# A change to a kernel

A Trainium2 kernel in raw Bass. Each change is traced through the code before it is run; then its result is given, and at the end why.

## The inputs

From the reference program:

~~~python
kernel_name = 'mk_vit_tower_d1_tok_img512_r4_83a207'
~~~

The reference program's inputs, by name, type and shape:

~~~text
x: float32 [64, 3, 112, 112]
L0_tok_W_patch: float32 [768, 128]
L0_tok_b_patch: float32 [128]
L0_tok_pos_embed: float32 [1, 49, 128]
L0_tok_W_coord: float32 [128, 8]
L0_tok_b_coord: float32 [8]
L0_tok_W_spinor: float32 [128, 4]
L0_tok_b_spinor: float32 [4]
L0_tok_W_embed: float32 [8, 128]
L0_tok_b_embed: float32 [128]
L0_tok_ln_gamma: float32 [128]
L0_tok_ln_beta: float32 [128]
L0_tok_W_out: float32 [128, 128]
L0_tok_b_out: float32 [128]
L0_attn_Lambda_re: float32 [128, 64]
L0_attn_Lambda_im: float32 [128, 64]
L0_attn_P: float32 [128, 64, 2]
L0_attn_B: float32 [128, 64, 2]
L0_attn_C: float32 [128, 64, 2]
L0_attn_D: float32 [128]
L0_attn_log_step: float32 [128]
L0_ffn_gate_w: float32 [8, 128]
L0_ffn_gate_b: float32 [8]
L0_ffn_sw1: float32 [2, 512, 128]
L0_ffn_sb1: float32 [2, 512]
L0_ffn_sw2: float32 [2, 128, 512]
L0_ffn_sb2: float32 [2, 128]
L0_ffn_rw1: float32 [8, 512, 128]
L0_ffn_rb1: float32 [8, 512]
L0_ffn_rw2: float32 [8, 128, 512]
L0_ffn_rb2: float32 [8, 128]
~~~

## The kernel

This version passes the check below. Parts that the changes do not touch are left out, as marked.

~~~python
from contextlib import ExitStack
import concourse.bass as bass
from concourse import mybir
F32 = mybir.dt.float32
F32R = mybir.dt.float32r
ALU = mybir.AluOpType
ACT = mybir.ActivationFunctionType
AX = mybir.AxisListType
B, C, IMG, P = 64, 3, 112, 16
NH = IMG // P
L = NH * NH
D = 128
DC, DS = 8, 4
N = 64
F = 512
FO = F // 128
NS, E = 2, 8
NX = NS + E
T = B * L
PAIR = 2 * L
NPAIR = B // 2
GP = 4
GT = GP * PAIR
NG = T // GT
TILES = 4
TI = B // TILES
TR = TI * NH
HR = TR // 2
KT = C * 2
HP = D // 2
CH = HP // TILES
CONV_H = 16
LN_EPS = 1e-5
KIND = 8
V_BPATCH, V_GAMMA, V_BETA, V_RB2 = 0, 1, 2, 3
V_SB2 = V_RB2 + E
V_B1 = V_SB2 + NS
NV = V_B1 + NX * FO
def tower(nc, x, W_patch, b_patch, pos_embed, W_coord, b_coord, W_spinor, b_spinor, W_embed, b_embed,
# ... lines 40 to 42 left out
    with ctx:
        base = (nc.sbuf_base + 31) // 32 * 32
        end = {}
        def place(name, shape, region, dt=F32):
            size = 4
            for n in shape[1:]:
                size *= n
            at = end[region]
            end[region] = (at + size + 31) // 32 * 32
            return nc.alloc_sbuf_tensor_at(name, shape, dt, offset=at)
        def region(name, start, size):
            end[name] = start
            return start + size
        def sem(name):
            return ctx.enter_context(nc.semaphore(name))
        at = base
        SA, SB_, SC, SH = 4 * F * NX * 4, PAIR * D * 4, 2 * NX * F * 4, NPAIR * D * 4
# ... lines 60 to 65 left out
        Xc = [place(f"Xc{c}", [TR, P * IMG], "a") for c in range(C)]
        Xr = [place(f"Xr{c}", [TR, NH, P, P], "a") for c in range(C)]
        patchT = place("patchT", [128, KT, NH, TR], "a")
# ... lines 69 to 75 left out
        wcT = place("wcT", [DC, D], "su")
        we = place("we", [DC, D], "su")
        bccol = place("bccol", [DC, 1], "su")
# ... lines 79 to 86 left out
        kk = place("kk", [L, D, KIND], "a")
# ... lines 88 to 96 left out
        Tt = place("Tt", [PAIR, PAIR, D], "b")
# ... lines 98 to 109 left out
        VR = place("VR", [128, HP, 2 * KIND], "b1")
        VQ = place("VQ", [128, HP, 2 * KIND], "b1")
        bT = place("bT", [128, CH, L], "b1")
        dT = place("dT", [128, CH, L], "b1")
        end["kt"] = end["b1"]
        kt = place("kt", [L, 12, D], "kt")
        RT = place("RT", [128, CH, L], "b1")
        QT = place("QT", [128, CH, L], "b1")
# ... lines 118 to 147 left out
        s2 = place("s2", [128, HP], "k")
# ... lines 149 to 165 left out
        kpad = nc.dram_tensor("kpad", [2 * L, D], F32).ap()
        cwd = nc.dram_tensor("cwd", [E, T], F32).ap()
        bank = [ctx.enter_context(nc.psum_tensor(f"bank{i}", [128, 512], F32)) for i in range(8)]
        ld_par, ld_tok, ld_vec = sem("ld_par"), sem("ld_tok"), sem("ld_vec")
        ld_x = [sem(f"ld_x{c}") for c in range(C)]
# ... lines 171 to 173 left out
        lsrep_ready, par_T, ls_T, vec_T = sem("lsrep_ready"), sem("par_T"), sem("ls_T"), sem("vec_T")
        wcT_ready, wce_T, tok_const, s2_ready = sem("wcT_ready"), sem("wce_T"), sem("tok_const"), sem("s2_ready")
        zero_ready, v_zeroed, pool_const = sem("zero_ready"), sem("v_zeroed"), sem("pool_const")
        bias_ready = sem("bias_ready")
        b_ready, sq_ready, rec_ready, r_ready, q_ready = (sem(n) for n in ("b_ready", "sq_ready", "rec_ready", "r_ready", "q_ready"))
        cauchy_done, kk_ready, at_ready, k_T, k_ready = (sem(n) for n in ("cauchy_done", "kk_ready", "at_ready", "k_T", "k_ready"))
        tp_done = [sem(f"tp_done{i}") for i in range(2)]
        tp_copied = [sem(f"tp_copied{i}") for i in range(2)]
        x_sorted = [sem(f"x_sorted{c}") for c in range(C)]
        proj_done, xT_ready, a_done, mani_read, xtok_ready, xtok_used, xn_ready = (
            [sem(f"{n}{i}") for i in range(2)] for n in
            ("proj_done", "xT_ready", "a_done", "mani_read", "xtok_ready", "xtok_used", "xn_ready"))
        xnT_done, xnT_ready, wout_done, h_ready, u_ready = (
            [sem(f"{n}{i}") for i in range(2)] for n in
            ("xnT_done", "xnT_ready", "wout_done", "h_ready", "u_ready"))
        stats_ready, rstd_ready = ([sem(f"{n}{i}") for i in range(2)] for n in ("stats_ready", "rstd_ready"))
        w_T, w_hi, w_lo = sem("w_T"), sem("w_hi"), sem("w_lo")
        conv_done, conv_read = sem("conv_done"), sem("conv_read")
# ... lines 192 to 196 left out
        def weights(i, w1, w2):
            return w1[:, i, :] if i < NX else w2[:, i - NX, :, :].rearrange("p o d -> p (o d)")
        def pairs(k, half):
            return bass.ds(2 * GP * k + GP * half, GP)
        @block.sync
        def _(sp_):
            def load_x(k, c):
                src = x[bass.ds(TI * k, TI), c].rearrange("b (p i) w -> b p (i w)", p=NH)
                sp_.dma_start(Xc[c][:, :], src).then_inc(ld_x[c], 16)
            for c in range(C):
                load_x(0, c)
# ... lines 208 to 210 left out
            with sp_.Fori(1, TILES) as k:
                for c in range(C):
                    sp_.wait_ge(x_sorted[c], k)
                    load_x(k, c)
            sp_.wait_ge(bias_ready, 1)
            sp_.wait_ge(st_zero, 16)
            for dst, src in ((raw1[:, 0:NS * FO, :], sw1), (raw1[:, NS * FO:NX * FO, :], rw1)):
                sp_.dma_start(dst, src.rearrange("e (o p) d -> p (e o) d", p=128)).then_inc(ld_raw, 16)
            for dst, src in ((raw2[:, 0:NS, :], sw2), (raw2[:, NS:NX, :], rw2)):
                sp_.dma_start(dst, src.rearrange("e d f -> d e f")).then_inc(ld_raw, 16)
            sp_.wait_ge(st_zero, 16)
            def zero_block(b):
                dst = Tt[(1 - b) * L:(2 - b) * L, b * L:(b + 1) * L, :].rearrange("m l h -> m (l h)")
                sp_.dma_start(dst, kpad[L:2 * L, :].rearrange("l h -> (l h)").unsqueeze(0).broadcast_to([L, L * D])).then_inc(ld_toep, 16)
            zero_block(1)
            sp_.wait_ge(k_T, 1)
# ... lines 227 to 230 left out
            for b in range(2):
                src = bass.AP(kpad.tensor, (L - 1) * D, [[D, L], [-D, L], [1, D]])
                sp_.dma_start(Tt[b * L:(b + 1) * L, b * L:(b + 1) * L, :], src).then_inc(ld_toep, 16)
            sp_.wait_ge(cwT_ready, 1)
            for blk in range(2):
                for q in range(16):
                    dst = cwd[:, (blk * 16 + q) * PAIR:(blk * 16 + q + 1) * PAIR]
                    sp_.dma_start(dst, cwT[q * E:(q + 1) * E, blk, :]).then_inc(st_cw, 16)
            sp_.wait_ge(st_cw, 32 * 16)
            def load_cw(c, e):
                src = cwd[e:e + 1, bass.ds(GT * c, GT)].broadcast_to([128, GT])
                sp_.dma_start(cwb[:, e, :], src).then_inc(ld_cw[e], 16)
            def store(c):
                sp_.wait_ge(out_ready, c + 1)
                dst = out.rearrange("b l d -> (b l) d")[bass.ds(GT * c, GT), :].rearrange("(p i) d -> i p d", p=GP)
                sp_.dma_start(dst, osb[:, :, :]).then_inc(st_out, 16)
            for e in range(E):
                load_cw(0, e)
# ... lines 249 to 257 left out
        def _(pool):
# ... lines 259 to 268 left out
            def inv_std(i, n):
                nc.gpsimd.tensor_tensor(rstd[i][:, 0:n], mv[i][:, 0:n, 1], eps[:, 0:n], ALU.add)
                pool.drain()
                return nc.gpsimd.tensor_tensor(rstd[i][:, 0:n], rstd[i][:, 0:n], mhalf[:, 0:n], ALU.pow)
            for k in range(TILES + 1):
                if k < TILES:
                    pool.wait_ge(rec_ready, k + 1)
                    pool.wait_ge(cauchy_done, k)
                    nc.gpsimd.tensor_tensor(QT[:, :, :], dT[:, :, :], bT[:, :, :], ALU.mult).then_inc(q_ready, 1)
                if k >= 1:
                    pool.wait_ge(stats_ready[1], k)
# ... lines 280 to 298 left out
        def _(act):
            def load(dst, src, s):
                act.dma_start(dst, src).then_inc(s, 16)
            load(ident[:, :], c_ident, ld_par)
            load(lsraw[:, :], log_step.rearrange("(a b) -> a b", b=2), ld_par)
            for dst, src in ((praw, P_), (braw, B_), (craw, C_)):
                load(dst[:, :, :], src.rearrange("(a b) n t -> a (b n) t", b=2), ld_par)
            for dst, src in ((lre, Lambda_re), (lim, Lambda_im)):
                load(dst[:, :], src.rearrange("(a b) n -> a (b n)", b=2), ld_par)
            load(tan2[:, :], c_tan[0:1, :].broadcast_to([128, L]), ld_par)
            load(tcol[:, :], c_tan[1, :].unsqueeze(1), ld_par)
            load(dft[:, :], c_dft, ld_par)
            def rows(v):
                return v.unsqueeze(0)
# ... lines 313 to 318 left out
            load(gwrow[:, :], gate_w, ld_vec)
            load(we[:, :], W_embed, ld_vec)
            load(bccol[:, :], b_coord.unsqueeze(1), ld_vec)
            load(Wp[:, :, :], W_patch.rearrange("(t p) d -> p t d", p=128), ld_tok)
            load(wsp[:, :], W_spinor, ld_tok)
            load(wout[:, :], W_out, ld_tok)
            load(brow[:, 0, :], rows(b_embed), ld_tok)
            load(brow[:, 1, :], rows(b_out), ld_tok)
            load(bsp[:, :], rows(b_spinor).broadcast_to([PAIR, DS]), ld_tok)
            load(gbb[:, :], rows(gate_b).broadcast_to([PAIR, E]), ld_tok)
            act.wait_ge(ls_T, 1)
            nc.scalar.activation(s2[:, :], bank[4][:, 0:HP], ACT.Exp, scale=-1.0).then_inc(s2_ready, 1)
            def copy_patches(k):
                for t in range(KT):
                    for i, (lo, hi) in enumerate(((0, 4), (4, NH))):
                        act.wait_ge(tp_done[i], KT * k + t + 1)
                        nc.scalar.copy(patchT[:, t, lo:hi, :].rearrange("p w r -> p (w r)"),
                                       bank[i][:, 0:(hi - lo) * TR]).then_inc(tp_copied[i], 1)
            def sort_pixels(k):
                for c in range(C):
                    act.wait_ge(ld_x[c], 16 * (k + 1))
                    nc.scalar.copy(Xr[c][:, :, :, :].rearrange("r w i j -> r i w j"),
                                   Xc[c][:, :].rearrange("r (i w j) -> r i w j", i=P, w=NH)).then_inc(x_sorted[c], 1)
            def back(k):
                for half in range(2):
                    act.wait_ge(xnT_done[half], k + 1)
                    nc.scalar.activation(xnT[half][:, :], bank[7 - half][:, 0:GT], ACT.Identity, scale=vcol[:, V_GAMMA:V_GAMMA + 1],
                                         bias=vcol[:, V_BETA:V_BETA + 1]).then_inc(xnT_ready[half], 1)
            def back_out(k):
                for half in range(2):
                    act.wait_ge(wout_done[half], k + 1)
                    nc.scalar.copy(h[:, pairs(k, half), :].rearrange("p g d -> p (g d)"), bank[4 + half][0:PAIR, :]).then_inc(h_ready[half], 1)
            def tile(k, first, more):
                if more:
                    sort_pixels(k + 1)
                act.wait_ge(b_ready, k + 1)
                nc.scalar.activation(dT[:, :, :], bT[:, :, :], ACT.Square).then_inc(sq_ready, 1)
                if not first:
                    back(k - 1)
                    back_out(k - 1)
                for half in range(2):
                    act.wait_ge(a_done[half], k + 1)
                    nc.scalar.copy(xtok[half][:, :, :].rearrange("p g d -> p (g d)"), bank[6 - 4 * half][0:PAIR, :]).then_inc(xtok_ready[half], 1)
                act.wait_ge(cauchy_done, k + 1)
                nc.scalar.copy(kk[:, bass.ds(2 * CH * k, 2 * CH), :].rearrange("p c v -> p (c v)"),
                               bank[3][0:L, 0:2 * CH * KIND]).then_inc(kk_ready, 1)
                if more:
                    copy_patches(k + 1)
            sort_pixels(0)
            copy_patches(0)
            act.wait_ge(tok_const, 1)
            tile(0, True, True)
            with act.Fori(1, TILES - 1) as k:
                tile(k, False, True)
            tile(TILES - 1, False, False)
            def high_weights(lo, hi):
                for i in range(lo, hi):
                    act.wait_ge(w_T, i + 1)
                    nc.scalar.copy(weights(i, w1h, w2h), bank[i % 3][:, :]).then_inc(w_hi, 1)
            high_weights(0, 3)
            back(TILES - 1)
            high_weights(3, 5)
            back_out(TILES - 1)
            act.wait_ge(k_T, 1)
            nc.scalar.copy(ksb[:, :], bank[3][0:L, 384:512]).then_inc(k_ready, 1)
            high_weights(5, NX)
            act.wait_ge(u_ready[0], TILES)
            act.wait_ge(u_ready[1], TILES)
            high_weights(NX, 2 * NX)
            def norm(j):
                act.wait_ge(rstd2, j + 1)
                if j >= 2:
                    act.wait_ge(y_T, j - 1)
                for g in range(GP):
                    last = nc.scalar.activation(yt[j % 2][:, g, :], h[:, j * GP + g, :], ACT.Identity,
                                                scale=rstd[j % 2][:, g:g + 1], bias=shift[j % 2][:, g:g + 1])
                last.then_inc(y_ready, 1)
            def high_y(j):
                act.wait_ge(y_T, j + 1)
                nc.scalar.copy(yh[:, j * GT:(j + 1) * GT], bank[4 + j % 4][:, 0:GT]).then_inc(yh_ready, 1)
            norm(0)
            for j in range(1, NG):
                norm(j)
                high_y(j - 1)
            high_y(NG - 1)
            act.wait_ge(lg_ready, 1)
            nc.scalar.activation(pr[:, :, :], lg[:, :, :], ACT.Exp).then_inc(exp_ready, 1)
            def chunk(c, first):
                for e in range(NX):
                    for o in range(FO):
                        act.wait_ge(up_done, FO * NX * c + FO * e + o + 1)
                        if o == 0 and not (first and e < 2):
                            act.wait_ge(split_done, 2 * (NX * c + e - 1))
                        nc.scalar.activation(gf[e % 2][:, o, :], bank[o][:, 0:GT], ACT.Gelu,
                                             bias=vcol[:, V_B1 + FO * e + o:V_B1 + FO * e + o + 1]).then_inc(act_done, 1)
# ... lines 414 to 417 left out
        def _(dve):
            V = nc.vector
            dve.wait_ge(ld_par, 16 * 10)
            V.tensor_copy(lsrep[:, :, :], lsraw[:, :].unsqueeze(2).broadcast_to([HP, 2, N])).then_inc(lsrep_ready, 1)
            dve.wait_ge(par_T, 1)
            V.tensor_copy(par[:, :, :].rearrange("p a b -> p (a b)"), bank[3][:, :])
# ... lines 424 to 448 left out
            V.tensor_copy(gwT[:, :], bank[5][:, 256:256 + E])
            V.tensor_copy(gwh[:, :], bank[5][:, 256:256 + E]).then_inc(wcT_ready, 1)
            dve.drain()
            V.tensor_tensor(gwl[:, :], gwT[:, :], gwh[:, :].bitcast(F32), ALU.subtract)
            V.tensor_scalar(posb[:, :], bank[5][:, 64:64 + L], vcol[:, V_BPATCH:V_BPATCH + 1], None, ALU.add)
            V.tensor_tensor(sb2s[:, :], vcol[:, V_SB2:V_SB2 + 1], vcol[:, V_SB2 + 1:V_SB2 + 2], ALU.add)
            dve.wait_ge(wce_T, 1)
            dve.wait_ge(ld_tok, 16 * 7)
            V.tensor_copy(wce[:, :], bank[6][:, 0:D])
            V.memset(ones[:, :].bitcast(F32), 1.0)
            V.tensor_tensor(brow[:, 0, :], brow[:, 0, :], bank[6][0:1, D:2 * D], ALU.add).then_inc(tok_const, 1)
            dve.drain()
            V.tensor_copy(bhi[:, :, :], brow[:, :, :])
            dve.drain()
            V.tensor_tensor(blo[:, :, :], brow[:, :, :], bhi[:, :, :].bitcast(F32), ALU.subtract).then_inc(bias_ready, 1)
            dve.wait_ge(s2_ready, 1)
            dve.wait_ge(pool_const, 1)
            dve.drain()
            def over_l(v, k):
                return v[:, bass.ds(CH * k, CH)].unsqueeze(2).broadcast_to([128, CH, L])
            def cauchy_b(k, first):
                if not first:
                    dve.wait_ge(q_ready, k)
                V.tensor_tensor(bT[:, :, :], over_l(s2, k), tan2[:, :].unsqueeze(1).broadcast_to([128, CH, L]), ALU.mult)
                dve.drain()
                V.tensor_tensor(bT[:, :, :], bT[:, :, :], over_l(par[:, 7, :], k), ALU.subtract).then_inc(b_ready, 1)
            def cauchy_r(k, first):
                dve.wait_ge(sq_ready, k + 1)
                V.tensor_tensor(dT[:, :, :], dT[:, :, :], over_l(a2, k), ALU.add)
                dve.drain()
                V.reciprocal(dT[:, :, :], dT[:, :, :]).then_inc(rec_ready, 1)
                dve.drain()
                if not first:
                    dve.wait_ge(cauchy_done, k)
                V.tensor_tensor(RT[:, :, :], dT[:, :, :], over_l(a1, k), ALU.mult).then_inc(r_ready, 1)
            def token_stats(i, at, src):
                for g in range(GP):
                    V.bn_stats(st[i][:, at + g, :], src(g))
                dve.drain()
                for g in range(GP):
                    last = V.bn_aggr(mv[i][:, at + g, :], st[i][:, at + g, :])
                return last
            def evacuate_x(k, half, first):
                dve.wait_ge(proj_done[half], k + 1)
                if not first:
                    dve.wait_ge(a_done[half], k)
                V.tensor_tensor(xT[half][:, :].rearrange("p (b h w) -> p b h w", b=HR // NH, h=NH),
                                bank[2 + half][:, 0:GT].rearrange("p (w b h) -> p b h w", w=NH, h=NH),
                                posb[:, :].rearrange("p (h w) -> p h w", h=NH).unsqueeze(1).broadcast_to([D, HR // NH, NH, NH]),
                                ALU.add).then_inc(xT_ready[half], 1)
            def spinors(k):
                dve.wait_ge(a_done[1], k + 1)
                V.tensor_tensor(sp[:, :, :], bank[7][0:PAIR, GT:GT + 2 * GP * DS].rearrange("p (g s) -> p g s", s=DS),
                                bsp[:, :].unsqueeze(1).broadcast_to([PAIR, 2 * GP, DS]), ALU.add)
                dve.drain()
                V.tensor_tensor(sp[:, :, :], sp[:, :, :], sp[:, :, :], ALU.mult)
                dve.drain()
                V.tensor_reduce(k0[:, :], sp[:, :, :], AX.X, ALU.add)
                dve.drain()
            def enhance(k, half):
                dve.wait_ge(xtok_ready[half], k + 1)
                for g in range(GP):
                    last = V.scalar_tensor_tensor(xe[half][:, g, :], bank[4 + half][0:PAIR, g * D:(g + 1) * D],
                                                  k0[:, GP * half + g:GP * half + g + 1], xtok[half][:, g, :], ALU.mult, ALU.add)
                last.then_inc(xtok_used[half], 1)
                dve.drain()
                last = token_stats(0, GP * half, lambda g: xe[half][:, g, :])
                if half == 1:
                    last.then_inc(stats_ready[0], 1)
            def first_norm(k):
                dve.wait_ge(rstd_ready[0], k + 1)
                for half in range(2):
                    for g in range(GP):
                        n = GP * half + g
                        last = V.tensor_scalar(xe[half][:, g, :], xe[half][:, g, :], mv[0][:, n, 0:1], rstd[0][:, n:n + 1],
                                               ALU.subtract, ALU.mult)
                    last.then_inc(xn_ready[half], 1)
            def output_stats(k):
                for half in range(2):
                    dve.wait_ge(h_ready[half], k + 1)
                    last = token_stats(1, GP * half, lambda g: h[:, 2 * GP * k + GP * half + g, :])
                last.then_inc(stats_ready[1], 1)
            def conv_input(k):
                dve.wait_ge(rstd_ready[1], k + 1)
                for half in range(2):
                    for g in range(GP):
                        n = GP * half + g
                        p = 2 * GP * k + n
                        last = V.tensor_scalar(u[:, p, :], h[:, p, :], mv[1][:, n, 0:1], rstd[1][:, n:n + 1], ALU.subtract, ALU.mult)
                    last.then_inc(u_ready[half], 1)
            def at_roots():
                dve.wait_ge(kk_ready, TILES)
                r00, i00, r01, i01, r10, i10, r11, i11 = (kk[:, :, i] for i in range(KIND))
                t = [kt[:, i, :] for i in range(12)]
                def tt(o, a, b, op):
                    V.tensor_tensor(t[o], a, b, op)
                tt(0, r01, r10, ALU.mult); tt(1, i01, i10, ALU.mult); tt(2, r01, i10, ALU.mult); tt(3, i01, r10, ALU.mult)
                V.tensor_scalar(t[4], r11, 1.0, None, ALU.add); tt(5, i11, i11, ALU.mult)
                dve.drain()
                tt(6, t[0], t[1], ALU.subtract); tt(7, t[2], t[3], ALU.add); tt(8, t[4], t[4], ALU.mult)
                dve.drain()
                tt(8, t[8], t[5], ALU.add); tt(0, t[6], t[4], ALU.mult); tt(1, t[7], i11, ALU.mult)
                tt(2, t[7], t[4], ALU.mult); tt(3, t[6], i11, ALU.mult)
                dve.drain()
                V.reciprocal(t[8], t[8]); tt(0, t[0], t[1], ALU.add); tt(2, t[2], t[3], ALU.subtract)
                dve.drain()
                tt(0, t[0], t[8], ALU.mult); tt(2, t[2], t[8], ALU.mult)
                dve.drain()
                tt(0, r00, t[0], ALU.subtract); tt(2, i00, t[2], ALU.subtract)
                dve.drain()
                V.tensor_scalar(t[1], t[2], tcol[:, 0:1], None, ALU.mult); V.tensor_scalar(t[3], t[0], tcol[:, 0:1], None, ALU.mult)
                dve.drain()
                tt(10, t[0], t[1], ALU.subtract)
                V.tensor_tensor(t[11], t[2], t[3], ALU.add).then_inc(at_ready, 1)
            def tile(k, first, more):
                if not first:
                    first_norm(k - 1)
                cauchy_b(k, first)
                for half in range(2):
                    evacuate_x(k, half, first)
                cauchy_r(k, first)
                if not first:
                    output_stats(k - 1)
                spinors(k)
                for half in range(2):
                    enhance(k, half)
                if not more:
                    at_roots()
                if not first:
                    conv_input(k - 1)
                dve.drain()
            tile(0, True, True)
            with dve.Fori(1, TILES - 1) as k:
                tile(k, False, True)
            tile(TILES - 1, False, False)
            def low_weights(lo, hi):
                for i in range(lo, hi):
                    dve.wait_ge(w_hi, i + 1)
                    V.tensor_tensor(weights(i, w1l, w2l), bank[i % 3][:, :], weights(i, w1h, w2h).bitcast(F32),
                                    ALU.subtract).then_inc(w_lo, 1)
            first_norm(TILES - 1)
            low_weights(0, 5)
            output_stats(TILES - 1)
            low_weights(5, 7)
            conv_input(TILES - 1)
            low_weights(7, 2 * NX)
            for i in range(D // CONV_H):
                dve.wait_ge(conv_done, i + 1)
                part = h[:, :, i * CONV_H:(i + 1) * CONV_H]
                V.tensor_tensor(part, part, bank[4 + i % 4][0:PAIR, :].rearrange("p (c g) -> p g c", c=CONV_H),
                                ALU.add).then_inc(conv_read, 1)
            dve.drain()
            def low_y(j):
                dve.wait_ge(yh_ready, j + 1)
                span = slice(j * GT, (j + 1) * GT)
                V.tensor_tensor(yl[:, span], bank[4 + j % 4][:, 0:GT], yh[:, span].bitcast(F32), ALU.subtract).then_inc(yl_ready, 1)
# ... lines 605 to 612 left out
            def split(c, e, first):
                for p in range(2):
                    dve.wait_ge(act_done, FO * NX * c + FO * e + 2 * p + 2)
                    if p == 0 and not (first and e < 2):
                        dve.wait_ge(down_done, NX * c + e - 1)
                    span = slice(2 * p, 2 * p + 2)
                    V.tensor_copy(gh[e % 2][:, span, :], gf[e % 2][:, span, :])
                    dve.drain()
                    V.tensor_tensor(gl[e % 2][:, span, :], gf[e % 2][:, span, :], gh[e % 2][:, span, :].bitcast(F32),
                                    ALU.subtract).then_inc(split_done, 1)
            def wide(v):
                return v[:, :].unsqueeze(2).broadcast_to([PAIR, NPAIR, E])
            revb = rev[:, :].unsqueeze(1).broadcast_to([PAIR, NPAIR, E])
            dve.wait_ge(gate_done, 1)
# ... lines 627 to 673 left out
            def output(c, first):
                dve.wait_ge(out_T, c + 1)
                if not first:
                    dve.wait_ge(st_out, 16 * c)
                V.tensor_tensor(osb[:, :, :], bank[7][0:PAIR, :].rearrange("p (g d) -> p g d", g=GP),
                                h[:, bass.ds(GP * c, GP), :], ALU.add).then_inc(out_ready, 1)
            def chunk(c, first, second):
                for e in range(NX):
# ... lines 682 to 687 left out
                    if e >= 2:
                        combine(c, e - 2, first)
            chunk(0, True, False)
            chunk(1, False, True)
            with dve.Fori(2, NG) as c:
                chunk(c, False, False)
            combine(NG - 1, NX - 2, False)
            output(NG - 1, False)
        @block.tensor
        def _(pe):
            MM, TP = nc.tensor.matmul, nc.tensor.transpose
            def to_columns(dst, src):
                rows_ = src.shape[0]
                return TP(dst, src, ident[0:rows_, 0:rows_])
            pe.wait_ge(ld_par, 16 * 10)
            for i, src in enumerate((praw[:, :, 0], praw[:, :, 1], braw[:, :, 0], braw[:, :, 1], craw[:, :, 0], craw[:, :, 1],
                                     lre[:, :], lim[:, :])):
                last = to_columns(bank[3][:, i * HP:(i + 1) * HP], src)
            last.then_inc(par_T, 1)
            pe.wait_ge(lsrep_ready, 1)
            to_columns(bank[4][:, 0:HP], lsrep[:, :, :].rearrange("p b n -> p (b n)")).then_inc(ls_T, 1)
            pe.wait_ge(ld_vec, 16 * 12)
            to_columns(bank[5][:, 0:NV], vrows[:, :])
            to_columns(bank[5][:, 64:64 + L], prow[:, :])
            to_columns(bank[5][0:DC, 128:256], wcrow[:, :])
            to_columns(bank[5][:, 256:256 + E], gwrow[:, :]).then_inc(vec_T, 1)
            pe.wait_ge(wcT_ready, 1)
            MM(bank[6][:, 0:D], wcT[:, :], we[:, :], start=True, stop=True)
            MM(bank[6][0:1, D:2 * D], bccol[:, :], we[:, :], start=True, stop=True).then_inc(wce_T, 1)
            def transpose_patches(k, first):
                for t in range(KT):
                    c, top = t // 2, t % 2
                    if top == 0:
                        pe.wait_ge(x_sorted[c], k + 1)
                    src = Xr[c][:, :, top * 8:top * 8 + 8, :].rearrange("r w i j -> r w (i j)")
                    for i, (lo, hi) in enumerate(((0, 4), (4, NH))):
                        if not (first and t == 0):
                            pe.wait_ge(tp_copied[i], KT * k + t)
                        for w in range(lo, hi):
                            last = to_columns(bank[i][:, (w - lo) * TR:(w - lo + 1) * TR], src[:, w, :])
                        last.then_inc(tp_done[i], 1)
            def project(k, half, first):
                if half == 0:
                    for i in range(2):
                        pe.wait_ge(tp_copied[i], KT * (k + 1))
                    if not first:
                        pe.wait_ge(xtok_ready[1], k)
                elif not first:
                    pe.wait_ge(kk_ready, k)
                for t in range(KT):
                    last = MM(bank[2 + half][:, 0:GT], Wp[:, t, :], patchT[:, t, :, half * HR:(half + 1) * HR],
                              start=t == 0, stop=t == KT - 1)
                last.then_inc(proj_done[half], 1)
            def add_bias(dst, i):
                for n, part in enumerate((bhi, blo)):
                    MM(dst[0:PAIR, :], ones[:, :], part[:, i, :].unsqueeze(1).broadcast_to([1, GP, D]), start=n == 0, stop=False)
            def embed(k, half, first):
                pe.wait_ge(xT_ready[half], k + 1)
                if not first:
                    pe.wait_ge(h_ready[half], k)
                    pe.wait_ge(xnT_ready[half], k)
                add_bias(bank[4 + half], 0)
                for g in range(GP):
                    tok = xT[half][:, g * PAIR:(g + 1) * PAIR]
                    MM(bank[4 + half][0:PAIR, g * D:(g + 1) * D], tok, wce[:, :], start=False, stop=g == GP - 1)
                    at = GT + DS * (GP * half + g)
                    MM(bank[7][0:PAIR, at:at + DS], tok, wsp[:, :], start=True, stop=True)
                    last = TP(bank[6 - 4 * half][0:PAIR, g * D:(g + 1) * D], tok, ident[:, :])
                last.then_inc(a_done[half], 1)
            def cauchy(k):
                pe.wait_ge(r_ready, k + 1)
                pe.wait_ge(q_ready, k + 1)
                for i in range(CH):
                    dst = bank[3][0:L, i * 2 * KIND:(i + 1) * 2 * KIND]
                    p = CH * k + i
                    MM(dst, RT[:, i, :], VR[:, p, :], start=True, stop=False)
                    last = MM(dst, QT[:, i, :], VQ[:, p, :], start=False, stop=True)
                last.then_inc(cauchy_done, 1)
            def transpose_norm(k, half):
                pe.wait_ge(xn_ready[half], k + 1)
                if half == 1:
                    pe.wait_ge(xtok_ready[0], k + 1)
                for g in range(GP):
                    last = to_columns(bank[7 - half][:, g * PAIR:(g + 1) * PAIR], xe[half][:, g, :])
                last.then_inc(xnT_done[half], 1)
            def project_out(k, half):
                pe.wait_ge(xnT_ready[half], k + 1)
                pe.wait_ge(xtok_used[half], k + 1)
                add_bias(bank[4 + half], 1)
                for g in range(GP):
                    last = MM(bank[4 + half][0:PAIR, g * D:(g + 1) * D], xnT[half][:, g * PAIR:(g + 1) * PAIR], wout[:, :],
                              start=False, stop=g == GP - 1)
                last.then_inc(wout_done[half], 1)
            def tile(k, first, more):
                for half in range(2):
                    project(k, half, first)
                if not first:
                    for half in range(2):
                        transpose_norm(k - 1, half)
                    for half in range(2):
                        project_out(k - 1, half)
                for half in range(2):
                    embed(k, half, first)
                cauchy(k)
                if more:
                    transpose_patches(k + 1, False)
            pe.wait_ge(tok_const, 1)
            pe.wait_ge(s2_ready, 1)
            transpose_patches(0, True)
            pe.wait_ge(bias_ready, 1)
            tile(0, True, True)
            with pe.Fori(1, TILES - 1) as k:
                tile(k, False, True)
            tile(TILES - 1, False, False)
            def transpose_weights(lo, hi):
                for i in range(lo, hi):
                    if i >= 3:
                        pe.wait_ge(w_lo, i - 2)
                    for o in range(FO):
                        src = raw1[:, i * FO + o, :] if i < NX else raw2[:, i - NX, o * 128:(o + 1) * 128]
                        last = to_columns(bank[i % 3][:, o * 128:(o + 1) * 128], src)
                    last.then_inc(w_T, 1)
            pe.wait_ge(ld_raw, 64)
            pe.wait_ge(xtok_ready[1], TILES)
            transpose_weights(0, 3)
            for half in range(2):
                transpose_norm(TILES - 1, half)
            transpose_weights(3, 5)
            for half in range(2):
                project_out(TILES - 1, half)
            pe.wait_ge(ld_skip, 16)
            pe.wait_ge(at_ready, 1)
            MM(bank[3][0:L, 384:512], dft[:, 0:L], kt[:, 10, :], start=True, stop=False)
            MM(bank[3][0:L, 384:512], dft[:, L:2 * L], kt[:, 11, :], start=False, stop=False)
            MM(bank[3][0:L, 384:512], ident[0:L, 0:L], skip[:, :], start=False, stop=True).then_inc(k_T, 1)
            transpose_weights(5, 2 * NX)
            pe.wait_ge(ld_toep, 64)
            for half in range(2):
                pe.wait_ge(u_ready[half], TILES)
                pe.wait_ge(h_ready[half], TILES)
                pe.wait_ge(xnT_ready[half], TILES)
            for i in range(D // CONV_H):
                if i >= 4:
                    pe.wait_ge(conv_read, i - 3)
                for c in range(CONV_H):
                    ch = i * CONV_H + c
                    last = MM(bank[4 + i % 4][0:PAIR, c * NPAIR:(c + 1) * NPAIR], Tt[:, :, ch], u[:, :, ch], start=True, stop=True)
                last.then_inc(conv_done, 1)
            def transpose_y(j):
                pe.wait_ge(y_ready, j + 1)
                if j < 4:
                    pe.wait_ge(conv_read, D // CONV_H)
                else:
                    pe.wait_ge(yl_ready, j - 3)
                for g in range(GP):
                    last = to_columns(bank[4 + j % 4][:, g * PAIR:(g + 1) * PAIR], yt[j % 2][:, g, :])
                last.then_inc(y_T, 1)
            def gate(j):
                pe.wait_ge(yl_ready, j + 1)
                for g in range(GP):
                    p = j * GP + g
                    dst = bank[3][0:PAIR, p * E:(p + 1) * E]
                    for n, (a, b) in enumerate(((yh, gwh), (yl, gwh), (yh, gwl), (yl, gwl))):
                        last = MM(dst, a[:, p * PAIR:(p + 1) * PAIR], b[:, :], start=n == 0, stop=n == 3)
                return last
            transpose_y(0)
# ... lines 854 to 860 left out
            def transpose_cw():
                pe.wait_ge(cw_ready, 1)
                for blk in range(2):
                    last = to_columns(bank[7][:, blk * PAIR:(blk + 1) * PAIR],
                                      cw[:, blk * 16:(blk + 1) * 16, :].rearrange("p g e -> p (g e)"))
                last.then_inc(cw_T, 1)
            def three(dst, hi_w, lo_w, hi_x, lo_x, start, stop):
                MM(dst, hi_w, hi_x, start=start, stop=False)
                MM(dst, hi_w, lo_x, start=False, stop=False)
                return MM(dst, lo_w, hi_x, start=False, stop=stop)
            def up(c, e, first):
                tok = bass.ds(GT * c, GT)
                for o in range(FO):
                    if not (first and e == 0):
                        pe.wait_ge(act_done, FO * (NX * c + e - 1) + o + 1)
                    elif o == 3:
                        pe.wait_ge(lg_ready, 1)
                    blk = slice(o * 128, (o + 1) * 128)
                    three(bank[o][:, 0:GT], w1h[:, e, blk], w1l[:, e, blk], yh[:, tok], yl[:, tok], True, True).then_inc(up_done, 1)
            def down(c, e, first):
                unit = max(e - 1, 0)
# ... lines 882 to 889 left out
            def output(c):
                pe.wait_ge(added, E * (c + 1))
                pe.wait_ge(out_ready, c)
                for g in range(GP):
                    last = TP(bank[7][0:PAIR, g * D:(g + 1) * D], acc[:, g * PAIR:(g + 1) * PAIR], ident[:, :])
                last.then_inc(out_T, 1)
            def chunk(c, first, last):
                for e in range(NX):
                    if e + 1 < NX:
                        up(c, e + 1, first)
                    elif not last:
                        up(c + 1, 0, False)
                    if e == 1:
                        transpose_cw() if first else output(c - 1)
                    down(c, e, first)
# ... lines 905 to 910 left out
_INS = ["x", "L0_tok_W_patch", "L0_tok_b_patch", "L0_tok_pos_embed", "L0_tok_W_coord", "L0_tok_b_coord",
# ... lines 912 to 916 left out
def kernel(**inputs):
# ... lines 918 to 935 left out
    for name, a in arrays.items():
        args.append(nc.dram_tensor(name, a.shape, _mybir.dt.from_np(a.dtype), kind="ExternalInput").ap())
    args.append(nc.dram_tensor("out", (B, L, D), _mybir.dt.float32, kind="ExternalOutput").ap())
# ... lines 939 to 942 left out
~~~

## The check

Each version is built for the chip and then run in the instruction-level simulator with its race detector on. The run must end, and the outputs must be finite and agree with the reference within bounds. A version can fail by a data race, a semaphore race, a deadlock, NaN or inf, wrong values, a read of memory that it has not written, or a refusal by the build. The simulator fills memory that was never written with NaN and refuses most reads of bytes that still belong to an earlier tile.

## Change 1, to the kernel above

~~~diff
--- before.py
+++ after.py
@@ -30,6 +30,8 @@
 HP = D // 2
 CH = HP // TILES
 CONV_H = 16
+W_CONV = 2 * NX - D // CONV_H
+W_NORM, W_OUT = 3, 6
 LN_EPS = 1e-5
 KIND = 8
 V_BPATCH, V_GAMMA, V_BETA, V_RB2 = 0, 1, 2, 3
@@ -326,19 +328,15 @@
             load(brow[:, 1, :], rows(b_out), ld_tok)
             load(bsp[:, :], rows(b_spinor).broadcast_to([PAIR, DS]), ld_tok)
             load(gbb[:, :], rows(gate_b).broadcast_to([PAIR, E]), ld_tok)
-            act.wait_ge(ls_T, 1)
-            nc.scalar.activation(s2[:, :], bank[4][:, 0:HP], ACT.Exp, scale=-1.0).then_inc(s2_ready, 1)
-            def copy_patches(k):
-                for t in range(KT):
-                    for i, (lo, hi) in enumerate(((0, 4), (4, NH))):
-                        act.wait_ge(tp_done[i], KT * k + t + 1)
-                        nc.scalar.copy(patchT[:, t, lo:hi, :].rearrange("p w r -> p (w r)"),
-                                       bank[i][:, 0:(hi - lo) * TR]).then_inc(tp_copied[i], 1)
-            def sort_pixels(k):
-                for c in range(C):
-                    act.wait_ge(ld_x[c], 16 * (k + 1))
-                    nc.scalar.copy(Xr[c][:, :, :, :].rearrange("r w i j -> r i w j"),
-                                   Xc[c][:, :].rearrange("r (i w j) -> r i w j", i=P, w=NH)).then_inc(x_sorted[c], 1)
+            def copy_patches(k, t):
+                for i, (lo, hi) in enumerate(((0, 4), (4, NH))):
+                    act.wait_ge(tp_done[i], KT * k + t + 1)
+                    nc.scalar.copy(patchT[:, t, lo:hi, :].rearrange("p w r -> p (w r)"),
+                                   bank[i][:, 0:(hi - lo) * TR]).then_inc(tp_copied[i], 1)
+            def sort_pixels(k, c):
+                act.wait_ge(ld_x[c], 16 * (k + 1))
+                nc.scalar.copy(Xr[c][:, :, :, :].rearrange("r w i j -> r i w j"),
+                               Xc[c][:, :].rearrange("r (i w j) -> r i w j", i=P, w=NH)).then_inc(x_sorted[c], 1)
             def back(k):
                 for half in range(2):
                     act.wait_ge(xnT_done[half], k + 1)
@@ -349,24 +347,27 @@
                     act.wait_ge(wout_done[half], k + 1)
                     nc.scalar.copy(h[:, pairs(k, half), :].rearrange("p g d -> p (g d)"), bank[4 + half][0:PAIR, :]).then_inc(h_ready[half], 1)
             def tile(k, first, more):
-                if more:
-                    sort_pixels(k + 1)
-                act.wait_ge(b_ready, k + 1)
-                nc.scalar.activation(dT[:, :, :], bT[:, :, :], ACT.Square).then_inc(sq_ready, 1)
-                if not first:
-                    back(k - 1)
-                    back_out(k - 1)
+                for t in range(KT):
+                    copy_patches(k, t)
+                    if t == 0:
+                        act.wait_ge(b_ready, k + 1)
+                        nc.scalar.activation(dT[:, :, :], bT[:, :, :], ACT.Square).then_inc(sq_ready, 1)
+                    if t == 2 and not first:
+                        back(k - 1)
+                    if t == 4 and not first:
+                        back_out(k - 1)
+                    if t % 2 == 1 and more:
+                        sort_pixels(k + 1, t // 2)
+                act.wait_ge(cauchy_done, k + 1)
+                nc.scalar.copy(kk[:, bass.ds(2 * CH * k, 2 * CH), :].rearrange("p c v -> p (c v)"),
+                               bank[5][0:L, 0:2 * CH * KIND]).then_inc(kk_ready, 1)
                 for half in range(2):
                     act.wait_ge(a_done[half], k + 1)
                     nc.scalar.copy(xtok[half][:, :, :].rearrange("p g d -> p (g d)"), bank[6 - 4 * half][0:PAIR, :]).then_inc(xtok_ready[half], 1)
-                act.wait_ge(cauchy_done, k + 1)
-                nc.scalar.copy(kk[:, bass.ds(2 * CH * k, 2 * CH), :].rearrange("p c v -> p (c v)"),
-                               bank[3][0:L, 0:2 * CH * KIND]).then_inc(kk_ready, 1)
-                if more:
-                    copy_patches(k + 1)
-            sort_pixels(0)
-            copy_patches(0)
-            act.wait_ge(tok_const, 1)
+            for c in range(C):
+                sort_pixels(0, c)
+            act.wait_ge(ls_T, 1)
+            nc.scalar.activation(s2[:, :], bank[4][:, 0:HP], ACT.Exp, scale=-1.0).then_inc(s2_ready, 1)
             tile(0, True, True)
             with act.Fori(1, TILES - 1) as k:
                 tile(k, False, True)
@@ -375,13 +376,13 @@
                 for i in range(lo, hi):
                     act.wait_ge(w_T, i + 1)
                     nc.scalar.copy(weights(i, w1h, w2h), bank[i % 3][:, :]).then_inc(w_hi, 1)
-            high_weights(0, 3)
+            high_weights(0, W_NORM)
             back(TILES - 1)
-            high_weights(3, 5)
+            high_weights(W_NORM, W_OUT)
             back_out(TILES - 1)
             act.wait_ge(k_T, 1)
             nc.scalar.copy(ksb[:, :], bank[3][0:L, 384:512]).then_inc(k_ready, 1)
-            high_weights(5, NX)
+            high_weights(W_OUT, NX)
             act.wait_ge(u_ready[0], TILES)
             act.wait_ge(u_ready[1], TILES)
             high_weights(NX, 2 * NX)
@@ -560,39 +561,40 @@
                 dve.drain()
                 tt(10, t[0], t[1], ALU.subtract)
                 V.tensor_tensor(t[11], t[2], t[3], ALU.add).then_inc(at_ready, 1)
-            def tile(k, first, more):
+            def tile(k, first):
                 if not first:
                     first_norm(k - 1)
-                cauchy_b(k, first)
+                    cauchy_b(k, first)
+                    cauchy_r(k, first)
+                    output_stats(k - 1)
                 for half in range(2):
                     evacuate_x(k, half, first)
-                cauchy_r(k, first)
-                if not first:
-                    output_stats(k - 1)
                 spinors(k)
                 for half in range(2):
                     enhance(k, half)
-                if not more:
-                    at_roots()
                 if not first:
                     conv_input(k - 1)
                 dve.drain()
-            tile(0, True, True)
-            with dve.Fori(1, TILES - 1) as k:
-                tile(k, False, True)
-            tile(TILES - 1, False, False)
+            cauchy_b(0, True)
+            cauchy_r(0, True)
+            tile(0, True)
+            with dve.Fori(1, TILES) as k:
+                tile(k, False)
             def low_weights(lo, hi):
                 for i in range(lo, hi):
                     dve.wait_ge(w_hi, i + 1)
                     V.tensor_tensor(weights(i, w1l, w2l), bank[i % 3][:, :], weights(i, w1h, w2h).bitcast(F32),
                                     ALU.subtract).then_inc(w_lo, 1)
+            low_weights(0, W_NORM)
             first_norm(TILES - 1)
-            low_weights(0, 5)
+            at_roots()
+            low_weights(W_NORM, W_OUT)
             output_stats(TILES - 1)
-            low_weights(5, 7)
+            low_weights(W_OUT, W_OUT + 2)
             conv_input(TILES - 1)
-            low_weights(7, 2 * NX)
+            low_weights(W_OUT + 2, W_CONV)
             for i in range(D // CONV_H):
+                low_weights(W_CONV + i, W_CONV + i + 1)
                 dve.wait_ge(conv_done, i + 1)
                 part = h[:, :, i * CONV_H:(i + 1) * CONV_H]
                 V.tensor_tensor(part, part, bank[4 + i % 4][0:PAIR, :].rearrange("p (c g) -> p g c", c=CONV_H),
@@ -711,40 +713,37 @@
             to_columns(bank[5][:, 64:64 + L], prow[:, :])
             to_columns(bank[5][0:DC, 128:256], wcrow[:, :])
             to_columns(bank[5][:, 256:256 + E], gwrow[:, :]).then_inc(vec_T, 1)
-            pe.wait_ge(wcT_ready, 1)
-            MM(bank[6][:, 0:D], wcT[:, :], we[:, :], start=True, stop=True)
-            MM(bank[6][0:1, D:2 * D], bccol[:, :], we[:, :], start=True, stop=True).then_inc(wce_T, 1)
-            def transpose_patches(k, first):
-                for t in range(KT):
-                    c, top = t // 2, t % 2
-                    if top == 0:
-                        pe.wait_ge(x_sorted[c], k + 1)
-                    src = Xr[c][:, :, top * 8:top * 8 + 8, :].rearrange("r w i j -> r w (i j)")
-                    for i, (lo, hi) in enumerate(((0, 4), (4, NH))):
-                        if not (first and t == 0):
-                            pe.wait_ge(tp_copied[i], KT * k + t)
-                        for w in range(lo, hi):
-                            last = to_columns(bank[i][:, (w - lo) * TR:(w - lo + 1) * TR], src[:, w, :])
-                        last.then_inc(tp_done[i], 1)
-            def project(k, half, first):
-                if half == 0:
-                    for i in range(2):
-                        pe.wait_ge(tp_copied[i], KT * (k + 1))
-                    if not first:
-                        pe.wait_ge(xtok_ready[1], k)
-                elif not first:
-                    pe.wait_ge(kk_ready, k)
-                for t in range(KT):
+            def transpose_patches(k, t, first):
+                c, top = t // 2, t % 2
+                if top == 0:
+                    pe.wait_ge(x_sorted[c], k + 1)
+                src = Xr[c][:, :, top * 8:top * 8 + 8, :].rearrange("r w i j -> r w (i j)")
+                for i, (lo, hi) in enumerate(((0, 4), (4, NH))):
+                    if not (first and t == 0):
+                        pe.wait_ge(tp_copied[i], KT * k + t)
+                    for w in range(lo, hi):
+                        last = to_columns(bank[i][:, (w - lo) * TR:(w - lo + 1) * TR], src[:, w, :])
+                    last.then_inc(tp_done[i], 1)
+            def project(k, t, first):
+                for i in range(2):
+                    pe.wait_ge(tp_copied[i], KT * k + t + 1)
+                if t == 0 and not first:
+                    pe.wait_ge(xtok_ready[1], k)
+                for half in range(2):
                     last = MM(bank[2 + half][:, 0:GT], Wp[:, t, :], patchT[:, t, :, half * HR:(half + 1) * HR],
                               start=t == 0, stop=t == KT - 1)
-                last.then_inc(proj_done[half], 1)
+                    if t == KT - 1:
+                        last.then_inc(proj_done[half], 1)
             def add_bias(dst, i):
                 for n, part in enumerate((bhi, blo)):
                     MM(dst[0:PAIR, :], ones[:, :], part[:, i, :].unsqueeze(1).broadcast_to([1, GP, D]), start=n == 0, stop=False)
             def embed(k, half, first):
                 pe.wait_ge(xT_ready[half], k + 1)
+                if half == 1:
+                    pe.wait_ge(kk_ready, k + 1)
                 if not first:
-                    pe.wait_ge(h_ready[half], k)
+                    if half == 0:
+                        pe.wait_ge(h_ready[0], k)
                     pe.wait_ge(xnT_ready[half], k)
                 add_bias(bank[4 + half], 0)
                 for g in range(GP):
@@ -754,11 +753,13 @@
                     MM(bank[7][0:PAIR, at:at + DS], tok, wsp[:, :], start=True, stop=True)
                     last = TP(bank[6 - 4 * half][0:PAIR, g * D:(g + 1) * D], tok, ident[:, :])
                 last.then_inc(a_done[half], 1)
-            def cauchy(k):
+            def cauchy(k, first):
+                if not first:
+                    pe.wait_ge(h_ready[1], k)
                 pe.wait_ge(r_ready, k + 1)
                 pe.wait_ge(q_ready, k + 1)
                 for i in range(CH):
-                    dst = bank[3][0:L, i * 2 * KIND:(i + 1) * 2 * KIND]
+                    dst = bank[5][0:L, i * 2 * KIND:(i + 1) * 2 * KIND]
                     p = CH * k + i
                     MM(dst, RT[:, i, :], VR[:, p, :], start=True, stop=False)
                     last = MM(dst, QT[:, i, :], VQ[:, p, :], start=False, stop=True)
@@ -778,27 +779,32 @@
                     last = MM(bank[4 + half][0:PAIR, g * D:(g + 1) * D], xnT[half][:, g * PAIR:(g + 1) * PAIR], wout[:, :],
                               start=False, stop=g == GP - 1)
                 last.then_inc(wout_done[half], 1)
-            def tile(k, first, more):
-                for half in range(2):
-                    project(k, half, first)
-                if not first:
-                    for half in range(2):
-                        transpose_norm(k - 1, half)
-                    for half in range(2):
-                        project_out(k - 1, half)
+            def tile(k, first):
+                for t in range(KT):
+                    transpose_patches(k, t, first)
+                    if t == 0 and first:
+                        pe.wait_ge(wcT_ready, 1)
+                        MM(bank[6][:, 0:D], wcT[:, :], we[:, :], start=True, stop=True)
+                        MM(bank[6][0:1, D:2 * D], bccol[:, :], we[:, :], start=True, stop=True).then_inc(wce_T, 1)
+                        pe.wait_ge(ld_tok, 16 * 7)
+                    if t >= 1:
+                        project(k, t - 1, first)
+                    if t == 2 and not first:
+                        for half in range(2):
+                            transpose_norm(k - 1, half)
+                    if t == 4 and not first:
+                        for half in range(2):
+                            project_out(k - 1, half)
+                project(k, KT - 1, first)
+                cauchy(k, first)
+                if first:
+                    pe.wait_ge(tok_const, 1)
+                    pe.wait_ge(bias_ready, 1)
                 for half in range(2):
                     embed(k, half, first)
-                cauchy(k)
-                if more:
-                    transpose_patches(k + 1, False)
-            pe.wait_ge(tok_const, 1)
-            pe.wait_ge(s2_ready, 1)
-            transpose_patches(0, True)
-            pe.wait_ge(bias_ready, 1)
-            tile(0, True, True)
-            with pe.Fori(1, TILES - 1) as k:
-                tile(k, False, True)
-            tile(TILES - 1, False, False)
+            tile(0, True)
+            with pe.Fori(1, TILES) as k:
+                tile(k, False)
             def transpose_weights(lo, hi):
                 for i in range(lo, hi):
                     if i >= 3:
@@ -807,12 +813,19 @@
                         src = raw1[:, i * FO + o, :] if i < NX else raw2[:, i - NX, o * 128:(o + 1) * 128]
                         last = to_columns(bank[i % 3][:, o * 128:(o + 1) * 128], src)
                     last.then_inc(w_T, 1)
+            def convolve(i):
+                if i >= 4:
+                    pe.wait_ge(conv_read, i - 3)
+                for c in range(CONV_H):
+                    ch = i * CONV_H + c
+                    last = MM(bank[4 + i % 4][0:PAIR, c * NPAIR:(c + 1) * NPAIR], Tt[:, :, ch], u[:, :, ch], start=True, stop=True)
+                last.then_inc(conv_done, 1)
             pe.wait_ge(ld_raw, 64)
             pe.wait_ge(xtok_ready[1], TILES)
-            transpose_weights(0, 3)
+            transpose_weights(0, W_NORM)
             for half in range(2):
                 transpose_norm(TILES - 1, half)
-            transpose_weights(3, 5)
+            transpose_weights(W_NORM, W_OUT)
             for half in range(2):
                 project_out(TILES - 1, half)
             pe.wait_ge(ld_skip, 16)
@@ -820,19 +833,15 @@
             MM(bank[3][0:L, 384:512], dft[:, 0:L], kt[:, 10, :], start=True, stop=False)
             MM(bank[3][0:L, 384:512], dft[:, L:2 * L], kt[:, 11, :], start=False, stop=False)
             MM(bank[3][0:L, 384:512], ident[0:L, 0:L], skip[:, :], start=False, stop=True).then_inc(k_T, 1)
-            transpose_weights(5, 2 * NX)
+            transpose_weights(W_OUT, W_CONV)
             pe.wait_ge(ld_toep, 64)
             for half in range(2):
                 pe.wait_ge(u_ready[half], TILES)
                 pe.wait_ge(h_ready[half], TILES)
                 pe.wait_ge(xnT_ready[half], TILES)
             for i in range(D // CONV_H):
-                if i >= 4:
-                    pe.wait_ge(conv_read, i - 3)
-                for c in range(CONV_H):
-                    ch = i * CONV_H + c
-                    last = MM(bank[4 + i % 4][0:PAIR, c * NPAIR:(c + 1) * NPAIR], Tt[:, :, ch], u[:, :, ch], start=True, stop=True)
-                last.then_inc(conv_done, 1)
+                convolve(i)
+                transpose_weights(W_CONV + i, W_CONV + i + 1)
             def transpose_y(j):
                 pe.wait_ge(y_ready, j + 1)
                 if j < 4:
~~~

### Trace

1. Hunks in diff order.
   - Constants: NX=10, so W_CONV = 20−8 = 12, W_NORM=3, W_OUT=6.
   - ACT: copy_patches/sort_pixels are per t/c; s2's Exp moves behind sort_pixels(0,·). tile interleaves patch copies, Square, back, back_out and sorts. kk is read from bank 5, before xtok. The tok_const wait goes.
   - ACT high_weights cuts become 3, 6, NX.
   - DVE: cauchy_r and output_stats move ahead of evacuate_x; at_roots moves after the loop, behind low_weights(0,3). The last eight low_weights interleave with the conv adds.
   - PE setup and tile: wce matmuls go inside tile(0) at t=0; transposes and project run per t; cauchy moves to bank 5, before embed; waits on kk_ready and h_ready move. The s2_ready wait goes.
   - PE tail: weight cuts at 3, 6, 12, then convolve(i) with weight 12+i.

2. Does tile 0 start? ACT sorts three channels (needs ld_x only), then waits `ls_T`, which PE increments before any x_sorted wait. PE at t=0 waits x_sorted[0]≥1, transposes into banks 0 and 1, then waits `wcT_ready` and increments `wce_T`. DVE needs wce_T for tok_const and bias_ready, then s2_ready, then b_ready=1. ACT copies t=0, then waits b_ready≥1. No cycle closes here.

3. Are project's operands loaded without the early tok_const wait? `pe.wait_ge(ld_tok, 16 * 7)` precedes project(0,0), and seven loads feed that semaphore, Wp among them. patchT[:,0] is covered by `tp_copied[i] >= KT*k+t+1`. Closed.

4. Banks at the start.
   - Bank 3 held the parameter transposes. DVE copies them to par before the gwh copy that increments wcT_ready, and VectorE's queue is strict FIFO; PE waits that semaphore before project writes bank 3. Lines 424 to 448 are out, so any drain there cannot be quoted.
   - Bank 5: posb is read after wcT_ready, but PE's next write is cauchy(0), behind `r_ready >= 1`, which follows drains on DVE.
   - Bank 4: s2's read precedes s2_ready, which DVE waits for before b_ready and r_ready, so embed(0,0) is behind it.
   - Bank 6: embed writes after tok_const, incremented by DVE's last read.

5. Can sort_pixels(k+1,0) overwrite Xr[0] too early? It follows copy_patches(k,1), which waits tp_done of both banks at 6k+2; those cover t=0 and t=1, the only readers of Xr[0]. c=1 and c=2 follow t=3 and t=5 likewise. SP reloads Xc[c] after x_sorted[c]≥k.

6. patchT reuse: ACT writes patchT[:,t] for tile k after tp_done ≥ 6k+t+1. Those transposes come after project(k−1,5) on PE, and the Trainium skill's TensorE page says matmuls complete in program order. Closed.

7. Bank 5 is the riskiest move. In tile k: project_out(k−1,1) writes it after xtok_used[1]≥k; ACT reads it in back_out and raises h_ready[1] to k; cauchy(k) waits `h_ready[1], k`; ACT reads 256 columns and raises kk_ready to k+1; embed(k,1) waits `kk_ready, k + 1` and add_bias starts a fresh group. The h_ready[1] wait dropped from embed stands earlier on PE, in cauchy. Each cauchy group finishes before the next start=True clears bits. Closed by the kk_ready wait.

8. Other banks in tile k.
   - Bank 2 holds xtok half 1: project t=0 waits xtok_ready[1]≥k. Bank 3 was evacuated before xT_ready[1], waited in embed(k−1,1).
   - The two halves accumulate in separate banks, so interleaving them clears no other group's bits. Transposes at t=2 go to banks 7 and 6, project_out at t=4 to banks 4 and 5.
   - Bank 6 is rewritten by embed(k,0), which waits xnT_ready[0] and not xnT_ready[1]; project_out(k−1,1) earlier waited xnT_ready[1]≥k. Closed.

9. Middle trip k=1, for a cycle. DVE: first_norm(0) (rstd_ready[0]≥1), then cauchy_b waits q_ready≥1, cauchy_r waits sq_ready≥2 and cauchy_done≥1. ACT gives sq_ready after copy_patches(1,0), tp_done≥7. PE t=2 needs xn_ready≥1 (given) and feeds back(0) at ACT t=2; PE t=4 feeds back_out(0) at ACT t=4. h_ready=1 releases output_stats(0) and cauchy(1). PE's projects need no evacuation of tile 1, so DVE evacuating later blocks nobody. ACT's kk copy precedes xtok, matching embed(1,1)'s wait for kk_ready≥2. Pool's visible order (QT, then stats_ready[1]) fits; lines 280 to 298 are out.

10. Cauchy buffers: bT is rewritten after q_ready≥k and DVE's own sq_ready≥k wait. Square writes dT after b_ready, behind the drain following RT's read and Pool's read. RT waits cauchy_done≥k; QT waits it on Pool. Closed.

11. Last trip and at_roots. kt aliases RT and QT; at_roots waits `kk_ready, TILES`, so all cauchy matmuls are complete. Its kk: does a weight write destroy it first? In region "a" the printed tiles before kk take 3·7168+3·7168+18816 = 61824 bytes. Weight placements are among the left-out lines; if w1h and w1l share the region ahead of w2l (20480 bytes each), kk lies past w1l, whose rows 0 to 2 are the only ones newly written before at_roots. Newly concurrent are w1h rows 3 to 5. The placement cannot be confirmed from print; this remains a small risk.

12. Tail counts. transpose_weights(3..5) needs w_lo 1..3, supplied by low_weights(0,3) before first_norm(3). PE's k_T needs at_ready, which follows without needing weight 3. i=6..8 need w_lo 4..6 from low_weights(3,6). i=9,10,11 need 7,8,9; low 8 needs w_hi 9 from high_weights(6,10), before the u_ready wait. DVE's low 10 and 11 need w_hi 11 and 12, after conv_input raised u_ready. PE waits ld_toep, whose copies follow k_T and hang on no later weight.

13. Interleave: convolve(0), weight 12 (w_lo≥10). DVE does low 12, then waits conv_done≥1. convolve(4) needs conv_read≥1, whose producer needs w_hi 13 and conv_done 1, both earlier. Weight 16 needs w_lo≥14, given by low 13 after conv_read 1. Last: weight 19 needs w_lo≥17, before convolve(7)'s add. DVE ends at low 19, then conv_done≥8. All twenty weights appear once.

14. Tail banks: weights use 0 to 2 behind xtok_ready[1]≥4 and tp_copied=24; convolution uses 4 to 7 behind h_ready, xnT_ready and u_ready. K's matmul uses bank 3, evacuated earlier. DVE's mv/rstd reads follow the Pool round trip or a drain.

15. Weighing: no printed fault was reached. The riskiest new access is cauchy in bank 5, closed by `pe.wait_ge(h_ready[1], k)` before and `pe.wait_ge(kk_ready, k + 1)` after. Unseen weight placement leaves some doubt towards a race or wrong values. The forecast is a pass.

Verdict before the run: it passes the check (chance of passing: 85 in 100).

### Result

The version passed the check.

## Why change 1 passed

A near version failed with a data race:

~~~text
PsumBankConflict: PSUM bank conflict (core 0): DVE READ(bank3) and the earlier PE WRITE(bank3) both use PSUM bank 3, partitions 0-31, and nothing orders them: the earlier instruction is PE instruction #79 and engine DVE is only synchronized with PE instructions through #69.
Prior Instruction I-2337 :  PE Matmult out=[dt.float32@bank3_set+64:[[512, 49], [1, 16]]] in=[dt.float32@VQ_101_set+64:[[1024, 128], [1, 16]], dt.float32@QT_106_set+196:[[784, 128], [1, 49]]] start_tensor_calc=False stop_tensor_calc=True tile_size=(128, 64) tile_position=(0, 0) 
[cut]
~~~

From that version to this one:

~~~diff
--- before.py
+++ after.py
@@ -361,5 +361,5 @@
                 act.wait_ge(cauchy_done, k + 1)
                 nc.scalar.copy(kk[:, bass.ds(2 * CH * k, 2 * CH), :].rearrange("p c v -> p (c v)"),
-                               bank[3][0:L, 0:2 * CH * KIND]).then_inc(kk_ready, 1)
+                               bank[5][0:L, 0:2 * CH * KIND]).then_inc(kk_ready, 1)
                 for half in range(2):
                     act.wait_ge(a_done[half], k + 1)
@@ -730,5 +730,4 @@
                 if t == 0 and not first:
                     pe.wait_ge(xtok_ready[1], k)
-                    pe.wait_ge(kk_ready, k)
                 for half in range(2):
                     last = MM(bank[2 + half][:, 0:GT], Wp[:, t, :], patchT[:, t, :, half * HR:(half + 1) * HR],
@@ -741,6 +740,9 @@
             def embed(k, half, first):
                 pe.wait_ge(xT_ready[half], k + 1)
+                if half == 1:
+                    pe.wait_ge(kk_ready, k + 1)
                 if not first:
-                    pe.wait_ge(h_ready[half], k)
+                    if half == 0:
+                        pe.wait_ge(h_ready[0], k)
                     pe.wait_ge(xnT_ready[half], k)
                 add_bias(bank[4 + half], 0)
@@ -752,9 +754,11 @@
                     last = TP(bank[6 - 4 * half][0:PAIR, g * D:(g + 1) * D], tok, ident[:, :])
                 last.then_inc(a_done[half], 1)
-            def cauchy(k):
+            def cauchy(k, first):
+                if not first:
+                    pe.wait_ge(h_ready[1], k)
                 pe.wait_ge(r_ready, k + 1)
                 pe.wait_ge(q_ready, k + 1)
                 for i in range(CH):
-                    dst = bank[3][0:L, i * 2 * KIND:(i + 1) * 2 * KIND]
+                    dst = bank[5][0:L, i * 2 * KIND:(i + 1) * 2 * KIND]
                     p = CH * k + i
                     MM(dst, RT[:, i, :], VR[:, p, :], start=True, stop=False)
@@ -793,5 +797,5 @@
                             project_out(k - 1, half)
                 project(k, KT - 1, first)
-                cauchy(k)
+                cauchy(k, first)
                 if first:
                     pe.wait_ge(tok_const, 1)
~~~

The easiest place to break is the accumulator of `cauchy`, which now runs before `embed`. `project` leaves half 1 of the patch projection in bank 3, and `evacuate_x` reads it after `proj_done[1]`. DVE has already released `r_ready` in `cauchy_r` before that read, and Pool's `q_ready` does not wait for it either, so neither wait of `cauchy` implies that bank 3 is free.

The near version kept `bank[3]` as `dst`. Its message shows this pair: a DVE read of bank 3 against a PE matmul with `VQ` and `QT` operands whose output starts at element offset 64 of bank 3 (i = 4), with nothing ordering them. The DVE instruction is not named; likely `evacuate_x` half 1. In the starting kernel `cauchy(k)` followed `embed`, whose `xT_ready[1]` wait protected bank 3.

Here `dst = bank[5][0:L, ...]` removes that pair. Bank 5 is guarded on both sides: `pe.wait_ge(h_ready[1], k)` follows ACT's read of the output projection, and `pe.wait_ge(kk_ready, k + 1)` follows ACT's copy to `kk` before `add_bias` rewrites the bank. Deciding rule, from the message and the Trainium skill's PSUM page: two engines on one bank and quadrant must be ordered. Removing either guard was not run.

The trace in hindsight. The forecast was right. Step 7 decided it: project_out, back_out, `cauchy`, the `kk` copy and `embed` form an ordered chain on bank 5, and 2·16·8 gives its 256 columns. Step 8 names the bank 3 evacuation that the near version's message concerns, but only for the next tile's `project`.

One clause is false: step 12 says that the `ld_toep` copies follow `k_T`, but `zero_block(1)` is issued before `sp_.wait_ge(k_T, 1)`. This is harmless, since that copy too hangs on no later weight. The recount holds: 61824 bytes in step 11, the needs w_lo 10, 14 and 17 in step 13, and seven `ld_tok` loads.

Step 11 assumed a left-out placement of the weight arrays against `kk`; step 4 rested partly on left-out drains, step 9 on a partly left-out Pool loop. The pass settles those doubts for the simulator's check, not for a chip.

To carry over. When a matmul group is moved ahead of the step whose wait proved its PSUM bank drained, check which engine still reads that bank and whether a remaining wait follows that read; if the group takes another bank, check the waits before its first write and after its last read.
